# A change to a kernel

A Trainium2 kernel in raw Bass. Each change is traced through the code before it is run; then its result is given, and at the end why.

## The inputs

From the reference program:

~~~python
kernel_name = 'mk_conv_preact_d4_conv_nchw256_e988b3'
~~~

The reference program's inputs, by name, type and shape:

~~~text
x: float32 [4, 256, 64, 64]
L0_conv_conv_w: float32 [256, 256]
L0_conv_bn1_g: float32 [256]
L0_conv_bn1_b: float32 [256]
L0_conv_bn1_m: float32 [256]
L0_conv_bn1_v: float32 [256]
L0_conv_dw_w: float32 [256, 1, 3, 3]
L0_conv_dw_b: float32 [256]
L0_conv_dwbn_g: float32 [256]
L0_conv_dwbn_b: float32 [256]
L0_conv_dwbn_m: float32 [256]
L0_conv_dwbn_v: float32 [256]
L0_conv_off_w: float32 [72, 256]
L0_conv_off_b: float32 [72]
L0_conv_mask_w: float32 [36, 256]
L0_conv_mask_b: float32 [36]
L0_conv_inproj_w: float32 [256, 256]
L0_conv_inproj_b: float32 [256]
L0_conv_outproj_w: float32 [256, 256]
L0_conv_outproj_b: float32 [256]
L0_conv_bn2_g: float32 [256]
L0_conv_bn2_b: float32 [256]
L0_conv_bn2_m: float32 [256]
L0_conv_bn2_v: float32 [256]
L0_conv_se_down_w: float32 [64, 256]
L0_conv_se_down_b: float32 [64]
L0_conv_se_up_w: float32 [256, 64]
L0_conv_se_up_b: float32 [256]
L0_conv_fc1_w: float32 [1024, 256]
L0_conv_fc1_b: float32 [1024]
L0_conv_fc2_w: float32 [256, 1024]
L0_conv_fc2_b: float32 [256]
L1_conv_base_kernel: float32 [8, 32, 32, 3, 3]
L1_conv_ap_w1: float32 [64, 256]
L1_conv_ap_b1: float32 [64]
L1_conv_ap_w2: float32 [8, 64]
L1_conv_ap_b2: float32 [8]
L1_conv_meta_w1: float32 [64, 256]
L1_conv_meta_b1: float32 [64]
L1_conv_meta_w2: float32 [256, 64]
L1_conv_meta_b2: float32 [256]
L2_conv_w_qkv: float32 [1536, 256]
L2_conv_w_out: float32 [256, 512]
L2_conv_b_out: float32 [256]
L2_conv_gamma: float32 [256]
L2_conv_beta: float32 [256]
L3_conv_w_hw: float32 [64, 4, 3, 3]
L3_conv_b_hw: float32 [64]
L3_conv_s_hw: float32 []
L3_conv_w_w: float32 [64, 4, 1, 11]
L3_conv_b_w: float32 [64]
L3_conv_s_w: float32 []
L3_conv_w_h: float32 [64, 4, 11, 1]
L3_conv_b_h: float32 [64]
L3_conv_s_h: float32 []
~~~

## The kernel

This version passes the check below. Parts that the changes do not touch are left out, as marked.

~~~python
from contextlib import ExitStack
import concourse.bass as bass
from concourse import mybir
ALU = mybir.AluOpType
ACT = mybir.ActivationFunctionType
AX_X = mybir.AxisListType.X
F32 = mybir.dt.float32
F16 = mybir.dt.float16
U32 = mybir.dt.uint32
B, C, H, W = 4, 256, 64, 64
P = 128
KC = C // P
HW = H * W
CHUNK = 512
ROWS = CHUNK // W
CHUNKS = HW // CHUNK
PAIRS = CHUNKS // 2
SUBS = CHUNK // P
TILES = HW // P
G, K2 = 4, 9
GC = C // G
PTS = G * K2
CORNERS = 4
# ... lines 24 to 31 left out
MAGIC = 12582912.0
TAB_ROWS = W + HW
TAB_STORES = 2
YPITCH = W + 2
YPLANE = (H + 2) * YPITCH
SETS, SC = 4, 64
HALFP = HW // 2
L3_STEPS = 4
PAIR_ROWS = H // 2 // L3_STEPS
PH_PITCH, PH_SIZE = W, (H // 2 + 5) * W
PW_PITCH, PW_SIZE = W + 5, (H // 2) * (W + 5) + 16
PX_PITCH, PX_SIZE = W + 1, (H // 2 + 1) * (W + 1) + 8
IMG2 = 9 * 1024
L3_TAPS_H = [(d, 0) for d in range(-2, 4)]
L3_TAPS_W = [(0, dx) for dx in range(-5, 6)]
L3_TAPS_X = [(d, dx) for d in (0, 1) for dx in (-1, 0, 1)]
# ... lines 48 to 53 stand in the diff
        ("bn2_g", 2), ("bn2_b", 2), ("bn2_m", 2), ("bn2_v", 2),
        ("outproj_b", 2), ("fc1_b", 8), ("fc2_b", 2), ("se_down_b", 1), ("se_up_b", 2),
        ("ap_b1", 1), ("ap_b2", 2), ("meta_b1", 1), ("meta_b2", 2),
        ("b_out", 2), ("gamma", 2), ("beta", 2), ("l3_b", 4), ("l3_s", 3),
        ("inproj_row", 256), ("om_row", 3 * PTS), ("ident", P), ("gavg", P), ("gavg2", P), ("dw_taps", K2), ("tap_x", K2), ("tap_y", K2), ("tap_nx", K2),
        ("gx_base", PTS), ("gy_base", TILES * K2), ("g_base", PTS)]
# ... lines 60 to 64 left out
A_CONV, A_INP, A_OM, A_DW = 0, 512, 1024, 1024 + 2 * 3 * PTS
# ... lines 66 to 75 left out
R_SIZE = R_ME2 + C
# ... lines 77 to 81 left out
class Own:
    def __init__(self, eng, sem):
        self.eng, self.sem, self.n, self.at, self.k = eng, sem, 0, 0, 0
    def enter(self, it, per):
        self.at, self.per, self.k = it * per, per, 0
    def leave(self, times):
        assert self.k == self.per, (self.k, self.per)
        self.n += self.per * times
        self.at, self.k = 0, 0
    def link(self, ins):
        self.k += 1
        ins.then_inc(self.sem, 1)
        self.eng.wait_ge(self.sem, self.at + (self.n + self.k))
    def settle(self):
        self.n, self.k = self.n + self.k, 0
def network_kernel(nc, x, par, wa, wr, wf, wq, w3, out):
    ctx = ExitStack()
    with ctx:
# ... lines 100 to 104 left out
        def sem(name):
            if name not in sems:
                sems[name] = ctx.enter_context(nc.semaphore(name))
            return sems[name]
# ... lines 109 to 120 left out
        idx = sb("idx", [P, 2, TILES * PTS], U32)
        idx_stage = sb("idx_stage", [P, 2, 2 * PTS], U32)
        wt = sb("wt", [P, TILES * PTS * CORNERS])
        dbuf = sb("dbuf", [P, 4, C])
        img1 = sb("img1", [P, KC * HW])
        img2 = sb("img2", [P, IMG2])
        cb = sb("cb", [P, 4 * 1024])
# ... lines 128 to 130 left out
        PS = ctx.enter_context(nc.psum_tensor("PS", [P, 8, 512], F32))
        def v(name, k=None, rows=P):
            a, w = COL[name]
            return params[0:rows, a:a + w] if k is None else params[0:rows, a + k:a + k + 1]
# ... lines 135 to 141 left out
        eps_c, one_c, neg_one = small(1), small(1), small(1)
        bnv, bninv, bnsh = small(6), small(6), small(6)
        cb1 = small(2)
        rsum, xmean, s_hid, s_z, s_e, s_g, s_ga, s_gc = (small(2) for _ in range(8))
# ... lines 146 to 151 left out
        kmax, cmax, knew, kneg, kdif, kalpha, ksum, esum = (small(KH) for _ in range(8))
        qmax, qsum = small(32), small(32)
        pooled = small(2)
        o_mv, o_sd, o_rs = small(4), small(2), small(1)
        e_mv, e_ms, e_gm = small(8), small(8), small(8)
        e_sq, e_var, e_sd, e_s, e_t, e_s1 = (small(SETS) for _ in range(6))
# ... lines 158 to 167 stand in the diff
        def chunk_of(t, k, c):
            return seg(t, c * CHUNK + k * HW, CHUNK)
        def padded(k, c, dy, dx):
            return seg(img2, c * (ROWS * YPITCH) + (k * YPLANE + dy * YPITCH + dx), ROWS * YPITCH)\
                .rearrange("p (r x) -> p r x", x=YPITCH)[:, :, 0:W]
        x3 = [ring[:].rearrange("p g c -> p (g c)")[:, 0:KC * HW], img1[:]]
        SIZES = (PH_SIZE, PW_SIZE, PX_SIZE)
        FIRST = [sum(SIZES[:f]) for f in range(4)]
        padf = [img2[:, FIRST[f]:FIRST[f + 1]] for f in range(3)]
        hold = [[wb_sb[:, FIRST[f]:FIRST[f + 1]] for f in range(3)],
                [wt[:, FIRST[f]:FIRST[f + 1]] for f in range(2)] + [img2[:, FIRST[3]:FIRST[3] + PX_SIZE]]]
# ... lines 179 to 184 left out
        obuf = [cb[:, j * HALFP:(j + 1) * HALFP] for j in range(2)] \
            + [idx[:].rearrange("p j n -> p (j n)")[:, 0:HALFP].bitcast(F32)]
        PAD_FORM = ((PH_PITCH, 2, 0), (PW_PITCH, 0, 5), (PX_PITCH, 0, 1))
        def pair_rows(s, j, form, part, d, dx):
            pitch, top, left = PAD_FORM[form]
            return seg(pads[j][form][part], s * (PAIR_ROWS * pitch) + ((top + d) * pitch + left + dx), PAIR_ROWS * pitch)\
                .rearrange("p (r x) -> p r x", x=pitch)[:, :, 0:W]
        def interior(form, late=0):
            pitch, top, left = PAD_FORM[form]
            at = (top + late) * pitch + left
            return padf[form][:, at:at + H // 2 * pitch].rearrange("p (r x) -> p r x", x=pitch)[:, :, 0:W]
        def by_parity(ap):
            return ap.rearrange("p (two r x) -> p two r x", two=2, x=W)
        def from_rows(ap):
            return ap.rearrange("p (r two x) -> p two r x", two=2, x=W)
# ... lines 200 to 205 left out
        def done(eng, name, n):
            eng.wait_ge(sem(name), n + (START + 1))
# ... lines 208 to 212 left out
        store_sems = [f"{name}{h}" for name in ("y_stored", "t_stored", "o_stored") for h in range(2)] \
# ... lines 214 to 216 left out
        class Barrier:
            def __init__(self, eng, me):
                self.eng, self.me, self.n = eng, me, 0
            def __call__(self):
                self.n += 1
                if self.me == "sp":
                    self.eng.sem_inc(sem("sp_phase"), 1)
# ... lines 224 to 234 left out
        class Stream:
# ... lines 236 to 252 left out
            def extra(self, gi, after=None):
                t = self.taken.get(gi, 0)
                for g in range(G):
                    self.unit(gi, t, g, 0)
                if after:
                    after(gi, t, 1)
                self.taken[gi] = t + 1
            def rest(self, eng, gi, after=None):
                first = self.taken.get(gi, 0)
                if first < TILES:
                    with eng.Fori(0, TILES - first) as i:
                        for g in range(G):
                            self.unit(gi, i + first, g, 0)
                        if after:
                            after(gi, i + first, 1)
                self.taken[gi] = TILES
        @block.gpsimd
        def _(pool):
            def unit(b, t, g, stage, at):
                pool.wait_ge(sem("ring_free"), t * G + (b * TILES * G + g + 1))
                pool.sem_inc(sem("unit_begun"), 1)
                for p in range(K2):
                    nc.gpsimd.indirect_dma_start(
                        out=ring[:, g, p * CORNERS * GC:(p + 1) * CORNERS * GC], out_offset=None,
                        in_=tab[b], in_offset=bass.IndirectOffsetOnAxis(
                            ap=idx_stage[:, stage, at + g * K2 + p:at + g * K2 + p + 1], axis=0),
                    ).then_inc(sem(f"gathered{g}"), 16)
            def quad(b, i, last):
                for stage in range(2):
                    pool.wait_ge(sem("idx_staged"), i * 2 + (b * TILES // 2 + stage + 1))
                    for h in range(2):
                        t = i * 4 + (2 * stage + h)
                        for g in range(G):
                            if h == 1 and g == G - 1 and not (last and stage == 1):
                                pool.wait_ge(sem("ring_free"), t * G + (b * TILES * G + g + 1))
                                nc.gpsimd.tensor_copy(idx_stage[:, 1 - stage, :], seg(idx[:, b % 2, :], t * PTS + PTS, 2 * PTS))\
# ... lines 289 to 298 stand in the diff
            for name in two_deep:
                sp.sem_inc(sem(name), START)
            for name in ("cS", "cQT"):
                sp.sem_inc(sem(name), 1)
            sp.sem_inc(sem("ring_free"), G)
            barrier = Barrier(sp, "sp")
            loads = {"wa": 0, "wb": 0}
            def store_sums(b, first, n):
                for j in range(n):
                    t = first + j
                    sp.wait_ge(sem("ring_free"), t * G + ((b * TILES + 1) * G + G))
                    sp.dma_start(d_dram[b][bass.ds(t, 1)].rearrange("a p c -> (a p) c"), dbuf[:, j, :])\
                        .then_inc(sem("d_stored"), 16)
            stream = Stream(lambda *u: None)
            def load_indices(b):
                sp.dma_start(idx[:, b % 2, :], idx_dram[b]).then_inc(sem("idx_loaded"), 16)
            def load_weights(b):
                sp.dma_start(wt[:], w_dram[b]).then_inc(sem("wt_loaded"), 16)
# ... lines 317 to 319 left out
            def chunks(part, gi, body, last_body=None, sums_first=False):
                def turn(i, run, streaming=True):
                    if not sums_first:
                        run(i)
                    if gi is not None and streaming:
                        store_sums(gi, i * TURNS[part] + stream.taken.get(gi, 0), TURNS[part])
                    if sums_first:
                        run(i)
                turns = PAIRS - 1 if last_body else PAIRS
                with sp.Fori(0, turns) as i:
                    turn(i, body)
                if last_body:
                    turn(turns, last_body, part != "L2b")
                stream.ended(part, gi, turns if part == "L2b" else PAIRS)
            def A(b, gi):
                if b == 0:
                    sp.dma_start(params[:], par).then_inc(sem("par_loaded"), 16)
                for k in range(KC):
                    sp.dma_start(img1[:, k * HW:(k + 1) * HW], x_img[b][:, k, :]).then_inc(sem(f"x_loaded{k}"), 16)
                load_pack("wa", wa_sb, wa)
# ... lines 340 to 346 stand in the diff
                    pieces = [(t, first, slot) for t in tab for slot in range(2) for first in (slot * HW, slot * HW + W // 2)]
                    for (t, first, slot), name in zip(pieces, store_sems + ["pads_stored"] * (len(pieces) - len(store_sems))):
                        sp.dma_start(t.rearrange("(g r) (s c) -> s r g c", g=G, s=2)[slot][first:first + W // 2],
                                     dbuf[0:W // 2, 0, 0:GC].unsqueeze(1).to_broadcast([W // 2, G, GC])).then_inc(sem(name), 16)
                    for name in store_sems:
                        sp.wait_ge(sem(name), 16)
                    sp.wait_ge(sem("pads_stored"), 16 * (len(pieces) - len(store_sems)))
                barrier()
                def body(i):
                    for h in range(2):
                        n, c = i * 2 + (b * CHUNKS + h), i * 2 + h
                        done(sp, "aY", n)
# ... lines 359 to 361 left out
                    for h in range(2):
                        n, c = i * 2 + (b * CHUNKS + h), i * 2 + h
                        done(sp, "aXE", n)
                        rows_at = tab[b].rearrange("(g r) c -> r g c", g=G)
                        for slot in range(2):
                            sp.dma_start(rows_at[bass.ds(c * CHUNK + (1 - slot) * W, CHUNK)][:, :, slot * GC:(slot + 1) * GC]
                                         .rearrange("(p s) g c -> p s g c", s=SUBS),
# ... lines 369 to 384 stand in the diff
                if b == 1:
                    load_indices(b)
                if gi is not None:
                    stream.extra(gi, store_sums)
                barrier()
            def F(b, gi):
# ... lines 391 to 403 left out
                def f1_last(i):
                    sp.wait_ge(sem("d_stored"), 16 * B * TILES + 16)
                    f1(i)
                if b < B - 1:
                    chunks("F1", gi, f1)
                else:
                    assert stream.taken[gi] == TILES - PAIRS
                    sp.wait_ge(sem("d_stored"), 16 * (B * TILES - PAIRS) + 16)
                    chunks("F1", gi, f1, f1_last, sums_first=True)
# ... lines 413 to 432 left out
            def L2(b, gi):
# ... lines 434 to 468 left out
                for h in range(2):
                    sp.wait_ge(sem(f"o_stored{h}"), 64 * PAIRS * (b + 1) + 16)
# ... lines 471 to 482 left out
            def L3():
# ... lines 484 to 492 left out
                def store(b, q, first, n):
                    for par in range(2):
                        dst = out[b][q * SC:(q + 1) * SC].rearrange("c (r two) x -> two c r x", two=2)[par]
                        src = x3[b % 2][par * SC:(par + 1) * SC, q * HALFP + first * W:q * HALFP + (first + n) * W]
                        sp.dma_start(dst[:, first:first + n, :], rows(src)).then_inc(sem(f"out_stored{q}"), 16)
# ... lines 498 to 521 left out
            for phase, b, gi in plan:
                if phase == "REST":
# ... lines 524 to 526 left out
                    sp.wait_ge(sem("d_stored"), 16 * TILES * (gi + 1) + 16)
# ... lines 528 to 537 left out
        def _(pe):
# ... lines 539 to 549 left out
            def loop(body):
                with pe.Fori(0, PAIRS) as i:
                    body(i)
            def A(b):
# ... lines 554 to 593 left out
                def a2(i, last_pair=False):
                    for h in range(2):
                        n, c = i * 2 + (b * CHUNKS + h), i * 2 + h
                        if not last_pair:
                            done(pe, "dZ", n)
                            depthwise(c + 2, h)
                        done(pe, "dT", n)
                        room(pe, "dE", n)
                        for s in range(SUBS):
                            for k in range(KC):
                                last = mm(PS[:, 4 + h, s * 3 * PTS:(s + 1) * 3 * PTS],
                                          ych[h][:, k * CHUNK + s * P:k * CHUNK + (s + 1) * P],
                                          om[:, k * 3 * PTS:(k + 1) * 3 * PTS], k == 0, k == KC - 1)
                        last.then_inc(sem("dO"), 1)
# ... lines 608 to 614 left out
            def F(b):
# ... lines 616 to 654 left out
                def f2(i):
                    for h in range(2):
                        n, c = i * 2 + (b * CHUNKS + h), i * 2 + h
                        def up(q):
                            room(pe, "gZ", n * 4 + q)
                            for j in range(2):
                                for k in range(KC):
                                    at = k * 4 * C + (2 * q + j) * P
# ... lines 663 to 665 left out
                        def down(q):
# ... lines 667 to 670 left out
                            for j in range(2):
                                for oc in range(KC):
                                    at = (2 * q + j) * C + oc * P
# ... lines 674 to 686 left out
            def L1(b):
# ... lines 688 to 702 left out
                def l1(i):
                    for h in range(2):
                        n, c = i * 2 + (b * CHUNKS + h), i * 2 + h
                        room(pe, "lX", n)
                        for k in range(KC):
                            for tap in range(K2):
                                at = R_SIZE + (k * K2 + tap) * P
# ... lines 710 to 714 left out
            def L2(b):
# ... lines 716 to 733 left out
                def la(i, last_pair=False):
                    for h in range(2):
# ... lines 736 to 780 left out
                        for half in range(2):
                            if not final:
                                pe.wait_ge(sem("cE"), n * 2 + (3 + half))
# ... lines 784 to 823 left out
            def L3():
# ... lines 825 to 828 left out
                def convolve(b, half, form):
# ... lines 830 to 832 left out
                    with pe.Fori(0, 2) as i:
                        if b or half:
                            pe.wait_ge(sem("eX"), i + (b * 12 + half * 6 + form * 2 - 5))
# ... lines 836 to 859 left out
        def _(act):
            barrier = Barrier(act, "act")
            count = {"gn": 0}
            def A_(o, i, f, **kw):
                return nc.scalar.activation(o, i, f, **kw)
            def loop(func, body):
                nc.scalar.preload_act_table(func)
                with act.Fori(0, PAIRS) as i:
                    body(i)
            def deviation():
                count["gn"] += 1
                act.wait_ge(sem("gn_var"), count["gn"])
                A_(gsd, gvar, ACT.Sqrt, bias=eps_c).then_inc(sem("gn_sd"), 1)
            def A(b):
                if b == 0:
                    act.wait_ge(sem("bn_var"), 1)
                    A_(bnv, bnv, ACT.Sqrt, bias=eps_c).then_inc(sem("bn_sd"), 1)
                deviation()
                barrier()
                def a1(i):
                    for h in range(2):
                        n = i * 2 + (b * CHUNKS + h)
                        m = i + b * PAIRS
                        done(act, "aC", n)
# ... lines 884 to 886 left out
                        for oc in range(KC):
                            last = A_(ych[h][:, oc * CHUNK:(oc + 1) * CHUNK], PS[:, 2 * h + oc, :], ACT.Identity,
                                      bias=cb1[:, oc:oc + 1], scale=bninv[:, oc:oc + 1])
                        last.then_inc(sem("aZ"), 1)
                    for h in range(2):
                        n, c = i * 2 + (b * CHUNKS + h), i * 2 + h
                        done(act, "aY", n)
# ... lines 894 to 896 left out
                loop(ACT.Identity, a1)
                barrier()
                for h in range(2):
                    act.wait_ge(sem(f"y_stored{h}"), 16 * KC * PAIRS * (b + 1) + 16)
                def a2(i):
                    for h in range(2):
                        n = i * 2 + (b * CHUNKS + h)
                        done(act, "dD", n)
                        room(act, "dO", n)
                        A_(ych[h][:, 0:CHUNK], PS[:, 2 * h, :], ACT.Identity, bias=bnsh[:, 2:3], scale=bninv[:, 2:3])
# ... lines 907 to 927 stand in the diff
                    for h in range(2):
                        n = i * 2 + (b * CHUNKS + h)
                        done(act, "fT", n)
                        room(act, "fO", n)
                        A_(i2[4 + h], PS[:, 2 * h:2 * h + 2, :].rearrange("p k n -> p (k n)"), ACT.Copy)\
                            .then_inc(sem("fC"), 1)
                    for h in range(2):
                        n, c = i * 2 + (b * CHUNKS + h), i * 2 + h
                        done(act, "fR", n)
                        for k in range(KC):
                            A_(chunk_of(img1, k, c), chunk_of(img1, k, c), ACT.Identity,
                               accum_out=seg(rsums, c + k * CHUNKS, 1))
                loop(ACT.Identity, f1)
                barrier()
                act.wait_ge(sem("se_z"), b + 1)
                A_(s_e, s_z, ACT.Exp, scale=-1.0).then_inc(sem("se_exp"), 1)
                barrier()
                def f2(i):
                    for h in range(2):
                        n = i * 2 + (b * CHUNKS + h)
                        for q in range(4):
                            done(act, "gH", n * 4 + q)
                            room(act, "gB", n * 4 + q)
                            for j in range(2):
                                last = A_(i2[4 + q % 2][:, j * CHUNK:(j + 1) * CHUNK], PS[:, 2 * (q % 2) + j, :], ACT.Identity,
                                          bias=fb[:, 2 * q + j:2 * q + j + 1])
                            last.then_inc(sem("gZ"), 1)
                loop(ACT.Identity, f2)
                barrier()
            def L1(b):
# ... lines 958 to 960 left out
                A_(mz, mz, ACT.Exp, scale=-1.0).then_inc(sem("l1_tanh"), 1)
# ... lines 962 to 976 left out
            def L2(b):
# ... lines 978 to 980 left out
                def normalised(c, h):
                    for k in range(KC):
                        last = A_(i2[h][:, k * CHUNK:(k + 1) * CHUNK], chunk_of(img1, k, c), ACT.Identity,
                                  bias=gn_t[:, k:k + 1], scale=gn_s[:, k:k + 1])
                    last.then_inc(sem("cXN"), 1)
                def exponentials(n):
                    act.wait_ge(sem("cS"), n + 1)
                    for half in range(2):
                        act.wait_ge(sem("cM"), n * 2 + (1 + half))
# ... lines 990 to 994 left out
                def la(i, last_pair=False):
                    for h in range(2):
                        n, c = i * 2 + (b * CHUNKS + h), i * 2 + h
                        act.wait_ge(sem("cX"), n + 1)
                        A_(cb[:, 0:SUBS * C], PS[:, 0:2, :].rearrange("p a n -> p (a n)"), ACT.Copy).then_inc(sem("cXT"), 1)
                        for s in range(SUBS):
# ... lines 1001 to 1003 left out
                            if s < 2:
                                act.wait_ge(sem("cQs"), n * 2 + (1 + s))
                                A_(QS[:, s * 1024:(s + 1) * 1024], QS[:, s * 1024:(s + 1) * 1024], ACT.Exp).then_inc(sem("cQe"), 1)
# ... lines 1007 to 1011 left out
                        for half in range(2):
                            act.wait_ge(sem("cQT"), n * 2 + (2 + half))
# ... lines 1014 to 1042 left out
            def L3():
                act.wait_ge(sem("o_var"), 1)
                A_(o_sd, o_mv.rearrange("p (k s) -> p s k", s=2)[:, 1, :], ACT.Sqrt, bias=eps_c).then_inc(sem("o_sd_ready"), 1)
                act.wait_ge(sem("o_bn_biased"), 1)
                def scaled(b):
                    for q in range(SETS):
                        m = b * SETS + q
                        act.wait_ge(sem(f"e_o{m % OBUFS}"), 16 * (m // OBUFS + 1))
                        at = q % 2 * KC + q // 2
                        A_(obuf[m % OBUFS], obuf[m % OBUFS], ACT.Identity, bias=obn4[:, SETS + at:SETS + at + 1], scale=obn4[:, at:at + 1])\
                            .then_inc(sem("eB"), 1)
                def normalised(b):
                    act.wait_ge(sem("e_var_ready"), b + 1)
                    A_(e_sd, e_var, ACT.Sqrt, bias=eps_c).then_inc(sem("e_sd_ready"), 1)
# ... lines 1057 to 1086 left out
        def _(dve):
            vec = nc.vector
            barrier = Barrier(dve, "dve")
            own = Own(dve, sem("dve_own"))
# ... lines 1091 to 1095 left out
            def unit(b, t, g, j):
                dve.wait_ge(sem(f"gathered{g}"), t * (16 * K2) + 16 * K2 * (b * TILES + 1))
                n = K2 * CORNERS // PARTS
                for part in range(PARTS):
                    rg = ring[:, g, part * n * GC:(part + 1) * n * GC].rearrange("p (k c) -> p k c", c=GC)
                    weights = seg(wt, t * (PTS * CORNERS) + (g * PARTS + part) * n, n)
                    last = vec.tensor_tensor(rg, rg, weights.unsqueeze(2).to_broadcast([P, n, GC]), ALU.mult)
                last.then_inc(sem("weighted"), 1)
                dve.wait_ge(sem("weighted"), t * G + (b * TILES * G + g + 1))
                if g == 0:
                    dve.wait_ge(sem("d_stored"), t * 16 + (16 * b * TILES + 16 - 16 * j))
                vec.tensor_reduce(dbuf[:, j, g * GC:(g + 1) * GC], ring[:, g, :].rearrange("p (k c) -> p c k", c=GC),
                                  AX_X, ALU.add).then_inc(sem("ring_free"), 1)
            stream = Stream(unit)
            def chunks(part, gi, per, body, last_body=None, sums_first=False):
                if gi is not None:
                    dve.wait_ge(sem("wt_loaded"), 16 * (gi + 1))
                turns = PAIRS - 1 if last_body else PAIRS
                own.settle()
                with dve.Fori(0, turns) as i:
                    own.enter(i, per)
                    stream.begin(part, gi, i)
                    if sums_first:
                        stream.finish()
                    body(i)
                    stream.finish()
                own.leave(turns)
                if last_body:
                    stream.begin(part, None if part == "L2b" else gi, turns)
                    last_body(turns)
                    stream.finish()
                stream.ended(part, gi, turns if part == "L2b" else PAIRS)
# ... lines 1128 to 1157 left out
            def clear_borders():
                for k in range(KC):
                    pl = img2[:, k * YPLANE:(k + 1) * YPLANE]
# ... lines 1161 to 1163 left out
            def setup():
                vec.memset(dbuf[:, 0, :], 0.0).then_inc(sem("zeros"), 1)
                vec.memset(eps_c, EPS)
                vec.memset(one_c, 1.0)
                vec.memset(neg_one, -1.0)
                dve.wait_ge(sem("par_loaded"), 16)
                for j, nm in enumerate(("bn1", "dwbn", "bn2")):
# ... lines 1171 to 1173 left out
                link(vec.reciprocal(bninv, bnv))
                for j, nm in enumerate(("bn1", "dwbn", "bn2")):
                    last = vec.tensor_tensor(bninv[:, 2 * j:2 * j + 2], bninv[:, 2 * j:2 * j + 2], v(nm + "_g"), ALU.mult)
                link(last)
                for j, nm in enumerate(("bn1", "dwbn", "bn2")):
                    last = vec.tensor_tensor(bnsh[:, 2 * j:2 * j + 2], bninv[:, 2 * j:2 * j + 2], v(nm + "_m"), ALU.mult)
                link(last)
                for j, nm in enumerate(("bn1", "dwbn", "bn2")):
                    last = vec.tensor_tensor(bnsh[:, 2 * j:2 * j + 2], v(nm + "_b"), bnsh[:, 2 * j:2 * j + 2], ALU.subtract)
                link(last)
                link(vec.tensor_tensor(gsq[:, 0:2], bninv[:, 2:4], v("dw_b"), ALU.mult))
                link(vec.tensor_tensor(bnsh[:, 2:4], bnsh[:, 2:4], gsq[:, 0:2], ALU.add))
            def A(b, gi):
                if b == 0:
                    setup()
# ... lines 1189 to 1197 stand in the diff
                dve.wait_ge(sem("a_bias"), b + 1)
                link(vec.tensor_tensor(cb1, PS[:, 6, 0:2], bninv[:, 0:2], ALU.mult))
                vec.tensor_tensor(cb1, cb1, bnsh[:, 0:2], ALU.add)
                for k in range(KC):
                    w_ = wa_sb[:, A_CONV + k * C:A_CONV + (k + 1) * C]
                    last = vec.tensor_scalar(w_, w_, gn_s[:, k:k + 1], None, ALU.mult)
                link(last)
                barrier()
                def a1(i):
                    for h in range(2):
                        n = i * 2 + (b * CHUNKS + h)
                        stream.give(1, 4)
                        done(dve, "aZ", n)
                        leaky(ych[h], ych[h]).then_inc(sem("aY"), 1)
                    for h in range(2):
                        n, m = i * 2 + (b * CHUNKS + h), i + b * PAIRS
                        done(dve, "aX", n)
                        dve.wait_ge(sem(f"t_stored{h}"), m * (16 * TAB_STORES) + 16)
                        vec.tensor_tensor(xpt[h].rearrange("p (s c) -> p s c", s=SUBS),
                                          PS[:, 4 + 2 * h:6 + 2 * h, :].rearrange("p a (s c) -> p (a s) c", s=2),
                                          v("inproj_row").unsqueeze(1).to_broadcast([P, SUBS, C]), ALU.add)\
                            .then_inc(sem("aXE"), 1)
                chunks("A1", gi, 0, a1)
                barrier()
                OM = img1[:, 0:TILES * 3 * PTS]
                def depthwise(i, streaming=True):
                    for tap in range(K2):
                        w_ = v("dw_taps", tap)
                        for h in range(2):
                            acc, src = rows(dwacc[h]), padded(1, i * 2 + h, tap // 3, tap % 3)
# ... lines 1228 to 1233 left out
                        if streaming and tap % 4 == 3:
                            stream.give(1, 16)
                    last.then_inc(sem("dW"), 1)
                def a2(i, last_pair=False):
                    for h in range(2):
                        n = i * 2 + (b * CHUNKS + h)
                        done(dve, "dZ", n)
                        leaky(ych[h], ych[h]).then_inc(sem("dT"), 1)
                        stream.give(1, 16)
                    if not last_pair:
                        depthwise(i + 1)
                    for h in range(2):
                        n, c = i * 2 + (b * CHUNKS + h), i * 2 + h
                        done(dve, "dO", n)
                        vec.tensor_tensor(seg(OM, c * (SUBS * 3 * PTS), SUBS * 3 * PTS).rearrange("p (s c) -> p s c", s=SUBS),
# ... lines 1249 to 1316 stand in the diff
                    for h in range(2):
                        n, m, c = i * 2 + (b * CHUNKS + h), i + b * PAIRS, i * 2 + h
                        stream.give(1, 4)
                        done(dve, "fO", n)
                        dve.wait_ge(sem(f"fY{h}"), m * 16 + 16)
                        for oc in range(KC):
                            last = vec.scalar_tensor_tensor(out=chunk_of(img1, oc, c), in0=PS[:, 4 + 2 * h + oc, :],
# ... lines 1324 to 1327 left out
                        stream.give(1, 4)
                chunks("F1", gi, 0, f1, sums_first=b == B - 1)
# ... lines 1330 to 1332 left out
                link(vec.tensor_reduce(rsum, rsums.rearrange("p (k c) -> p k c", k=KC), AX_X, ALU.add))
# ... lines 1334 to 1343 left out
                link(vec.reciprocal(s_g, s_g))
# ... lines 1345 to 1455 left out
            def L2(b, gi):
# ... lines 1457 to 1466 left out
                def maximum(n):
                    for half in range(2):
                        s2 = slice(2 * half, 2 * half + 2)
                        dve.wait_ge(sem("cK"), n * 2 + (1 + half))
# ... lines 1471 to 1474 left out
                        dve.wait_ge(sem("cM"), n * 2 + (1 + half))
                        last = vec.tensor_copy(kmax[:, s2], knew[:, s2])
                    link(last)
                def la(i, last_pair=False):
                    for h in range(2):
                        n = i * 2 + (b * CHUNKS + h)
                        for half in range(2):
                            q3 = PS[:, 2 - 2 * half:4 - 2 * half, :].rearrange("p s (a d) -> p (s a) d", d=DH)
                            mx = qmax[:, half * 16:(half + 1) * 16]
                            dve.wait_ge(sem("cQ"), n * 2 + (1 + half))
                            link(vec.tensor_reduce(mx, q3, AX_X, ALU.max))
                            dve.wait_ge(sem("cQT"), n * 2 + 1)
                            vec.tensor_tensor(QS[:, half * 1024:(half + 1) * 1024].rearrange("p (a d) -> p a d", d=DH), q3,
                                              mx.unsqueeze(2).to_broadcast([P, 16, DH]), ALU.subtract).then_inc(sem("cQs"), 1)
# ... lines 1489 to 1493 left out
                        vec.tensor_tensor(qs3, qs3, qsum.unsqueeze(2).to_broadcast([P, 32, DH]), ALU.mult).then_inc(sem("cQn"), 1)
# ... lines 1495 to 1535 left out
            def quantise():
                loaded("wa")
                at = 0
# ... lines 1539 to 1546 left out
            def L3():
# ... lines 1548 to 1556 left out
                vec.tensor_tensor(o_sh, v("beta"), o_sh, ALU.subtract).then_inc(sem("o_bn_ready"), 1)
                vec.memset(img2[:, 0:FIRST[3]], 0.0).then_inc(sem("e_cleared"), 1)
                bias = v("l3_b")
                dve.wait_ge(sem("o_bn_moved"), 64)
                shift = obn4[:, SETS:].rearrange("p (j k) -> p j k", j=2)
                vec.tensor_tensor(shift, shift, bias.rearrange("p (k j) -> p j k", j=2), ALU.add).then_inc(sem("o_bn_biased"), 1)
# ... lines 1563 to 1595 left out
                def finish(b, half, form):
                    for i in range(2):
                        k = b * 12 + half * 6 + form * 2 + i
                        dve.wait_ge(sem("eC"), k + 1)
                        at = (form + 1) * HALFP + (half * 2 + i) * CHUNK
# ... lines 1601 to 1729 left out
~~~

## The check

Each version is built for the chip and then run in the instruction-level simulator with its race detector on. The run must end, and the outputs must be finite and agree with the reference within bounds. A version can fail by a data race, a semaphore race, a deadlock, NaN or inf, wrong values, a read of memory that it has not written, or a refusal by the build. The simulator fills memory that was never written with NaN and refuses most reads of bytes that still belong to an earlier tile.

## Change 1, to the kernel above

~~~diff
--- before.py
+++ after.py
@@ -48,6 +48,7 @@
 L3_TAPS = len(L3_TAPS_H) + len(L3_TAPS_W) + len(L3_TAPS_X)
 START = 2
 OBUFS = 3
+HALF = TILES // 2
 PARTS = 4
 VECS = [("bn1_g", 2), ("bn1_b", 2), ("bn1_m", 2), ("bn1_v", 2),
         ("dwbn_g", 2), ("dwbn_b", 2), ("dwbn_m", 2), ("dwbn_v", 2), ("dw_b", 2),
@@ -158,10 +159,22 @@
         o_bn = small(2 * KC)
         obn4 = small(2 * SETS)
         assert used[0] <= 496, used[0]
+        def count_of(b, half):
+            return 1 + half if b == 0 else b + 2
+        def terms(b, half):
+            if b == 0:
+                n = HALF * PTS
+                slots = [img1[:, TILES * 3 * PTS + j * n:TILES * 3 * PTS + (j + 1) * n] for j in range(8)]
+                at = TILES * 3 * PTS + 8 * n
+                return slots, [img1[:, at + j * HALF * G:at + (j + 1) * HALF * G] for j in range(2)]
+            n = TILES * PTS
+            return [img1[:, 3456 + j * n:3456 + (j + 1) * n] for j in range(4)] \
+                + [img2[:, 4608 + j * n:4608 + (j + 1) * n] for j in range(4)], \
+                [cb[:, j * TILES * G:(j + 1) * TILES * G] for j in range(2)]
         coef = cb[:, 0:KC * K2 * K2]
         ych = [cb[:, h * 1024:(h + 1) * 1024] for h in range(2)]
         xpt = [cb[:, (2 + h) * 1024:(3 + h) * 1024] for h in range(2)]
-        dwacc = [img1[:, TILES * 3 * PTS + h * CHUNK:TILES * 3 * PTS + (h + 1) * CHUNK] for h in range(2)]
+        dwacc = [PS[:, 2 * h + 1, :] for h in range(2)]
         i2 = [img2[:, j * 1024:(j + 1) * 1024] for j in range(9)]
         def seg(t, start, n):
             return t[:, bass.ds(start, n)]
@@ -289,10 +302,21 @@
                                     .then_inc(sem("idx_staged"), 1)
                             unit(b, t, g, stage, h * PTS)
             for b in range(B):
-                pool.wait_ge(sem("idx_loaded"), 16 * (b + 1))
+                if b == 0:
+                    for h in range(2):
+                        pool.wait_ge(sem(f"t_stored{h}"), 16 * TAB_STORES * PAIRS + 16)
+                    pool.wait_ge(sem("idx_made"), 1)
+                else:
+                    pool.wait_ge(sem("idx_loaded"), 16 * (b + 1))
                 nc.gpsimd.tensor_copy(idx_stage[:, 0, :], idx[:, b % 2, 0:2 * PTS]).then_inc(sem("idx_staged"), 1)
-                with pool.Fori(0, TILES // 4 - 1) as i:
-                    quad(b, i, False)
+                first = 0
+                if b == 0:
+                    first = HALF // 4 - 1
+                    with pool.Fori(0, first) as i:
+                        quad(b, i, False)
+                    pool.wait_ge(sem("idx_loaded"), 16)
+                with pool.Fori(0, TILES // 4 - 1 - first) as i:
+                    quad(b, i + first, False)
                 quad(b, TILES // 4 - 1, True)
         @block.sync
         def _(sp):
@@ -340,7 +364,7 @@
                 if b == B - 1:
                     load_pack("wb", wb_sb, wf)
                 if gi is not None:
-                    for _ in range(1 if b == B - 1 else 2):
+                    for _ in range(B - 1 - b):
                         stream.extra(gi, store_sums)
                 if b == 0:
                     sp.wait_ge(sem("zeros"), 1)
@@ -369,16 +393,20 @@
                                          xpt[h].rearrange("p (s g c) -> p s g c", s=SUBS, g=G)).then_inc(sem(f"t_stored{h}"), 16)
                 chunks("A1", gi, body)
                 barrier()
-                chunks("A2", gi, lambda i: None)
+                if gi is not None:
+                    chunks("A2", gi, lambda i: None)
                 for h in range(2):
                     sp.wait_ge(sem(f"y_stored{h}"), 16 * KC * PAIRS * (b + 1) + 16)
                     sp.wait_ge(sem(f"t_stored{h}"), 16 * TAB_STORES * PAIRS * (b + 1) + 16)
-                barrier()
                 if b == 0:
+                    for _ in range(2):
+                        stream.extra(0, store_sums)
+                    barrier()
                     barrier()
                     return
-                sp.wait_ge(sem("idx_made"), b + 1)
-                sp.wait_ge(sem("w_made"), b + 1)
+                barrier()
+                sp.wait_ge(sem("idx_made"), count_of(b, 1))
+                sp.wait_ge(sem("w_made"), count_of(b, 1))
                 sp.dma_start(w_dram[b], img2[:, 0:TILES * PTS * CORNERS]).then_inc(sem("w_stored"), 16)
                 sp.dma_start(idx_dram[b], img1[:, 0:TILES * PTS].bitcast(U32)).then_inc(sem("w_stored"), 16)
                 sp.wait_ge(sem("w_stored"), 32 * b)
@@ -907,21 +935,32 @@
                         act.wait_ge(sem("dW"), i + (b * PAIRS + 1))
                         A_(ych[h][:, CHUNK:], dwacc[h], ACT.Identity, bias=bnsh[:, 3:4], scale=bninv[:, 3:4])\
                             .then_inc(sem("dZ"), 1)
-                loop(ACT.Identity, a2)
-                barrier()
-                T = lambda j: img1[:, 3456 + j * 1152:3456 + (j + 1) * 1152] if j < 4 else \
-                    img2[:, 4608 + (j - 4) * 1152:4608 + (j - 3) * 1152]
-                act.wait_ge(sem("dx_dy"), b + 1)
-                A_(T(2), T(0), ACT.Abs, bias=neg_one)
-                A_(T(3), T(1), ACT.Abs, bias=neg_one)
-                A_(T(0), T(0), ACT.Abs)
-                A_(T(1), T(1), ACT.Abs).then_inc(sem("act_own"), 1)
-                act.wait_ge(sem("act_own"), b * 1 + 1)
-                for j in (0, 1, 2, 3):
-                    last = A_(T(j), T(j), ACT.Relu, bias=one_c, scale=-1.0)
-                last.then_inc(sem("hats"), 1)
-                act.wait_ge(sem("logit_less"), b + 1)
-                A_(T(6), T(6), ACT.Exp).then_inc(sem("mask_exp"), 1)
+                def hats(half):
+                    t_, _ = terms(b, half)
+                    nth = count_of(b, half)
+                    act.wait_ge(sem("dx_dy"), nth)
+                    A_(t_[2], t_[0], ACT.Abs, bias=neg_one)
+                    A_(t_[3], t_[1], ACT.Abs, bias=neg_one)
+                    A_(t_[0], t_[0], ACT.Abs)
+                    A_(t_[1], t_[1], ACT.Abs).then_inc(sem("act_own"), 1)
+                    act.wait_ge(sem("act_own"), nth)
+                    for j in (0, 1, 2, 3):
+                        last = A_(t_[j], t_[j], ACT.Relu, bias=one_c, scale=-1.0)
+                    last.then_inc(sem("hats"), 1)
+                    act.wait_ge(sem("logit_less"), nth)
+                    A_(t_[6], t_[6], ACT.Exp).then_inc(sem("mask_exp"), 1)
+                if b == 0:
+                    nc.scalar.preload_act_table(ACT.Identity)
+                    with act.Fori(0, PAIRS // 2) as i:
+                        a2(i)
+                    hats(0)
+                    for i in range(PAIRS // 2, PAIRS):
+                        a2(i)
+                    barrier()
+                else:
+                    loop(ACT.Identity, a2)
+                    barrier()
+                hats(1)
                 barrier()
             def F(b):
                 def f1(i):
@@ -1189,9 +1228,10 @@
                 clear_borders()
                 if gi is not None:
                     dve.wait_ge(sem("wt_loaded"), 16 * (gi + 1))
-                    stream.extra(gi)
+                    if b < B - 1:
+                        stream.extra(gi)
                 image_stats(b)
-                if gi is not None and b < B - 1:
+                if b == 1:
                     stream.extra(gi)
                 moments_from(stats)
                 loaded("wa")
@@ -1249,68 +1289,87 @@
                                           PS[:, 4 + h, 0:SUBS * 3 * PTS].rearrange("p (s c) -> p s c", s=SUBS),
                                           v("om_row").unsqueeze(1).to_broadcast([P, SUBS, 3 * PTS]), ALU.add)\
                             .then_inc(sem("dE"), 1)
+                OM3 = OM.rearrange("p (t c) -> p t c", c=3 * PTS)
+                def index(half):
+                    t0, n = (half * HALF, HALF) if b == 0 else (0, TILES)
+                    t_, (top, scale) = terms(b, half)
+                    nth = count_of(b, half)
+                    ox, oy, ml = (OM3[:, t0:t0 + n, j * PTS:(j + 1) * PTS] for j in range(3))
+                    tp = lambda a: a.rearrange("p (t c) -> p t c", c=PTS)
+                    t4 = lambda a: a.rearrange("p (t g k) -> p t g k", g=G, k=K2)
+                    g3 = lambda a: a.rearrange("p (t g) -> p t g", g=G)
+                    part = slice(t0 * PTS, (t0 + n) * PTS)
+                    def less_maximum():
+                        ml4 = ml.rearrange("p t (g k) -> p t g k", k=K2)
+                        link(vec.tensor_reduce(g3(top), ml4, AX_X, ALU.max))
+                        vec.tensor_tensor(t4(t_[6]), ml4, g3(top).unsqueeze(3).to_broadcast([P, n, G, K2]), ALU.subtract)\
+                            .then_inc(sem("logit_less"), 1)
+                    if b:
+                        less_maximum()
+                    vec.tensor_tensor(tp(t_[0]), ox, v("gx_base").unsqueeze(1).to_broadcast([P, n, PTS]), ALU.add)
+                    link(vec.tensor_tensor(t4(t_[1]), oy.rearrange("p t (g k) -> p t g k", k=K2),
+                                           v("gy_base").rearrange("p (t k) -> p t k", k=K2)[:, t0:t0 + n, :].unsqueeze(2)
+                                           .to_broadcast([P, n, G, K2]), ALU.add))
+                    for a, t in ((0, 4), (1, 5)):
+                        last = vec.tensor_scalar(t_[t], t_[a], 0.0, float(W - 2), ALU.max, ALU.min)
+                    link(last)
+                    for t in (4, 5):
+                        last = vec.tensor_scalar(t_[t], t_[t], -0.5, MAGIC, ALU.add, ALU.add)
+                    link(last)
+                    for t in (4, 5):
+                        last = vec.tensor_scalar(t_[t], t_[t], -MAGIC, None, ALU.add)
+                    link(last)
+                    for a, t in ((0, 4), (1, 5)):
+                        last = vec.tensor_tensor(t_[a], t_[a], t_[t], ALU.subtract)
+                    last.then_inc(sem("dx_dy"), 1)
+                    link(vec.scalar_tensor_tensor(out=t_[7], in0=t_[5], scalar=float(W), in1=t_[4], op0=ALU.mult, op1=ALU.add))
+                    made = idx[:, 0, part] if b == 0 else img1[:, 0:TILES * PTS].bitcast(U32)
+                    vec.tensor_tensor(tp(made), tp(t_[7]), v("g_base").unsqueeze(1).to_broadcast([P, n, PTS]), ALU.add)\
+                        .then_inc(sem("idx_made"), 1)
+                    if b == 0:
+                        if half == 1:
+                            dve.wait_ge(sem("idx_made"), 2)
+                            dve.sem_inc(sem("idx_loaded"), 16)
+                        less_maximum()
+                    if gi is not None or half == 1:
+                        stream.extra(gi or 0)
+                    dve.wait_ge(sem("mask_exp"), nth)
+                    link(vec.tensor_reduce(g3(top), t4(t_[6]), AX_X, ALU.add))
+                    link(vec.reciprocal(scale, top))
+                    link(vec.tensor_tensor(t4(t_[6]), t4(t_[6]), g3(scale).unsqueeze(3).to_broadcast([P, n, G, K2]), ALU.mult))
+                    dve.wait_ge(sem("hats"), nth)
+                    vec.tensor_tensor(t_[4], t_[1], t_[6], ALU.mult)
+                    link(vec.tensor_tensor(t_[5], t_[3], t_[6], ALU.mult))
+                    Wt = (wt[:, t0 * PTS * CORNERS:(t0 + n) * PTS * CORNERS] if b == 0 else img2[:, 0:4608])\
+                        .rearrange("p (n j) -> p j n", j=CORNERS)
+                    for j, (my, wx) in enumerate(((4, 0), (5, 0), (4, 2), (5, 2))):
+                        last = vec.tensor_tensor(Wt[:, j, :], t_[my], t_[wx], ALU.mult)
+                    last.then_inc(sem("w_made"), 1)
+                    if b == 0:
+                        dve.wait_ge(sem("w_made"), nth)
                 depthwise(0, False)
+                if b == 0:
+                    own.settle()
+                    with dve.Fori(0, PAIRS // 2) as i:
+                        own.enter(i, K2 - 1)
+                        a2(i)
+                    own.leave(PAIRS // 2)
+                    index(0)
+                    a2(PAIRS // 2)
+                    stream.unit(0, 0, 0, 0)
+                    a2(PAIRS // 2 + 1, True)
+                    for g in range(1, G):
+                        stream.unit(0, 0, g, 0)
+                    stream.taken[0] = 1
+                    index(1)
+                    barrier()
+                    dve.sem_inc(sem("wt_loaded"), 16)
+                    barrier()
+                    return
                 chunks("A2", gi, K2 - 1, a2, lambda i: a2(i, True))
                 barrier()
-                T = lambda j: img1[:, 3456 + j * 1152:3456 + (j + 1) * 1152] if j < 4 else \
-                    img2[:, 4608 + (j - 4) * 1152:4608 + (j - 3) * 1152]
-                om3 = OM.rearrange("p (t c) -> p t c", c=3 * PTS)
-                ox, oy, ml = (om3[:, :, j * PTS:(j + 1) * PTS] for j in range(3))
-                tp = lambda a: a.rearrange("p (t c) -> p t c", c=PTS)
-                t9 = lambda a: a.rearrange("p (t k) -> p t k", k=K2)
-                def less_maximum():
-                    link(vec.tensor_reduce(stats8(0), ml4(ml), AX_X, ALU.max))
-                    vec.tensor_tensor(t9(T(6)).rearrange("p (t g) k -> p t g k", g=G), ml4(ml),
-                                      stats8(0).unsqueeze(3).to_broadcast([P, TILES, G, K2]), ALU.subtract)\
-                        .then_inc(sem("logit_less"), 1)
-                if b:
-                    less_maximum()
-                vec.tensor_tensor(tp(T(0)), ox, v("gx_base").unsqueeze(1).to_broadcast([P, TILES, PTS]), ALU.add)
-                link(vec.tensor_tensor(T(1).rearrange("p (t g k) -> p t g k", g=G, k=K2), oy.rearrange("p t (g k) -> p t g k", k=K2),
-                                       v("gy_base").rearrange("p (t k) -> p t k", k=K2).unsqueeze(2).to_broadcast([P, TILES, G, K2]),
-                                       ALU.add))
-                for a, t in ((0, 4), (1, 5)):
-                    last = vec.tensor_scalar(T(t), T(a), 0.0, float(W - 2), ALU.max, ALU.min)
-                link(last)
-                for t in (4, 5):
-                    last = vec.tensor_scalar(T(t), T(t), -0.5, MAGIC, ALU.add, ALU.add)
-                link(last)
-                for t in (4, 5):
-                    last = vec.tensor_scalar(T(t), T(t), -MAGIC, None, ALU.add)
-                link(last)
-                for a, t in ((0, 4), (1, 5)):
-                    last = vec.tensor_tensor(T(a), T(a), T(t), ALU.subtract)
-                last.then_inc(sem("dx_dy"), 1)
-                link(vec.scalar_tensor_tensor(out=T(7), in0=T(5), scalar=float(W), in1=T(4), op0=ALU.mult, op1=ALU.add))
-                made = idx[:, 0, :] if b == 0 else img1[:, 0:TILES * PTS].bitcast(U32)
-                vec.tensor_tensor(tp(made), tp(T(7)), v("g_base").unsqueeze(1).to_broadcast([P, TILES, PTS]), ALU.add)\
-                    .then_inc(sem("idx_made"), 1)
-                if b == 0:
-                    dve.wait_ge(sem("idx_made"), 1)
-                    dve.sem_inc(sem("idx_loaded"), 16)
-                    less_maximum()
-                else:
-                    stream.extra(gi)
-                dve.wait_ge(sem("mask_exp"), b + 1)
-                link(vec.tensor_reduce(stats8(0), T(6).rearrange("p (t g k) -> p t g k", g=G, k=K2), AX_X, ALU.add))
-                link(vec.reciprocal(stats8(1), stats8(0)))
-                link(vec.tensor_tensor(T(6).rearrange("p (t g k) -> p t g k", g=G, k=K2), T(6).rearrange("p (t g k) -> p t g k", g=G, k=K2),
-                                       stats8(1).unsqueeze(3).to_broadcast([P, TILES, G, K2]), ALU.mult))
-                dve.wait_ge(sem("hats"), b + 1)
-                vec.tensor_tensor(T(4), T(1), T(6), ALU.mult)
-                link(vec.tensor_tensor(T(5), T(3), T(6), ALU.mult))
-                Wt = (wt[:] if b == 0 else img2[:, 0:4608]).rearrange("p (n j) -> p j n", j=CORNERS)
-                for j, (my, wx) in enumerate(((4, 0), (5, 0), (4, 2), (5, 2))):
-                    last = vec.tensor_tensor(Wt[:, j, :], T(my), T(wx), ALU.mult)
-                last.then_inc(sem("w_made"), 1)
-                if b == 0:
-                    dve.wait_ge(sem("w_made"), 1)
-                    dve.sem_inc(sem("wt_loaded"), 16)
-                barrier()
-            def stats8(j):
-                return cb[:, j * 128:(j + 1) * 128].rearrange("p (t g) -> p t g", g=G)
-            def ml4(ml):
-                return ml.rearrange("p t (g k) -> p t g k", k=K2)
+                index(1)
+                barrier()
             def F(b, gi):
                 loaded("wb")
                 def f1(i):
~~~

### Trace

1. The hunks, in order.
- `HALF = TILES // 2` = 16.
- `count_of` and `terms` are added. `dwacc` moves from img1 to `PS[:, 2 * h + 1, :]`, banks 1 and 3.
- Pool, image 0: waits on `t_stored0/1` and `idx_made`, three quads, then `idx_loaded`, then the other quads.
- SP: the leading extras become `range(B - 1 - b)`. Image 0 skips the A2 chunks and stores two tiles' sums before its two barriers. The `idx_made` and `w_made` counts change.
- ACT: `hats(half)`. For image 0, `hats(0)` stands between two halves of a2, then the rest of a2, `barrier()`, `hats(1)`, `barrier()`.
- DVE extras: one if b < 3, one more if b == 1.
- DVE: `index(half)`. Image 0 runs index(0), the remaining a2 turns, unit 0, index(1), `barrier()`, `sem_inc` on `wt_loaded`, `barrier()`.

2. Space in `terms`, b = 0. TILES*3*PTS = 3456 and n = 16*36 = 576. Eight slots end at 3456 + 4608 = 8064, and two stretches of 64 end at 8192 = KC*HW. This exactly fills img1. OM occupies 0..3456, so there is no overlap. img2 stays untouched, as it must while depthwise still reads it. For b > 0, n = 1152: 3456 + 4608 = 8064 in img1 and 4608 + 4608 = 9216 = IMG2.

3. `dwacc` in PSUM. ACT reads `PS[:, 2 * h, :]` (banks 0, 2) for the PE half and banks 1, 3 for the DVE half; om uses banks 4 and 5. Could DVE and ACT meet in bank 1 or 3? ACT waits on `dW` before reading. DVE does `done(dve, "dZ", n)` for both h before `depthwise(i + 1)`. The accesses alternate. The Trainium skill's PSUM page allows DVE fp32 writes but only one PSUM tensor input per instruction; the source is `padded(...)` in img2, so the accumulator would be the single PSUM operand. The arithmetic lines 1228 to 1233 are left out.

4. Pool, image 0. `first = HALF // 4 - 1` = 3. Quads 0..2 handle tiles 0..11. The last prefetch of quad 2 has t = 11 and copies tiles 12 and 13, inside index half 0. Quad 3 has t = 15 and prefetches tiles 16 and 17 from half 1, but `pool.wait_ge(sem("idx_loaded"), 16)` stands before it. DVE raises that after `idx_made` reaches 2. The second loop gives quads 3..6 and the last is 7, so all eight run.

5. Table readiness. The pool waits for 16*2*4 + 16 = 144 on each `t_stored`. The initial 16 comes from the pad stores and the other 128 from the four pairs' two stores. The SP waited for all pads before issuing those stores, so the whole of `tab[0]` is ordered before the gathers.

6. Early units. Unit (0,0) needs `gathered0` at 144. The pool needs `ring_free` ≥ 1 and the SP seeded 4. `wt` for tiles 0..15 is covered by `dve.wait_ge(sem("w_made"), nth)` with nth = 1. After four groups `ring_free` = 8, and SP's `store_sums(0, 0, 1)` waits for 0*4 + 4 + 4 = 8. Tile 1 in index(1) waits for `d_stored` ≥ 32. If the first 16 came from the pads (the rest of `store_sems` is left out), the tile 0 store supplies the next 16. SP's second store waits for 12, which tile 1 gives. Taken counts are 2 on both engines.

7. Extras for b ≥ 1. SP: 2, 1, 0. DVE: b = 1 gives 2, b = 2 gives 1, b = 3 gives 0. Each has one more at the end of A. The counts agree. `TURNS` and the plan are left out, so the totals per stream cannot be formed.

8. First half of image 0 on ACT and DVE. DVE runs turns 0 and 1, then index(0), raising `dx_dy` to 1. ACT runs turns 0 and 1, then `hats(0)` with nth = 1. `less_maximum` raises `logit_less` to 1, ACT raises `mask_exp` and `hats`, and DVE goes on. DVE's turns 2 and 3 are then matched by ACT's `for i in range(PAIRS // 2, PAIRS)`. No cycle here.

9. Second half: does ACT reach `hats(1)`? DVE runs `index(1)`, which raises `dx_dy` to 2 and `logit_less` to 2, does tile 1, then stops at `dve.wait_ge(sem("mask_exp"), nth)` with nth = count_of(0, 1) = 2. Its next `barrier()` comes after index(1) returns. The sole source of the second `mask_exp` is `A_(t_[6], t_[6], ACT.Exp).then_inc(sem("mask_exp"), 1)` in `hats(1)`. On ACT for b = 0, the text after the last a2 turn is `barrier()`, and only then `hats(1)`.

10. Does anything pair the barriers differently? Both engines carry two after a2. In the old text DVE had `chunks("A2", ...)`, `barrier()`, the index work, `barrier()`, so ACT's first barrier met DVE's before the index work. Now DVE's counterpart comes after index(1). ACT waits at it for DVE's arrival, while DVE waits for `mask_exp` = 2, which ACT gives only past it. The SP arrives: its two stores need only tiles 0 and 1, which precede the `mask_exp` wait. That does not help, since DVE is the missing party.

11. What rests on unseen lines: the body of `Barrier.__call__` is left out beyond its own count and the SP's increment of `sp_phase`. If ACT's barrier waits for DVE's arrival, as the name and the paired calls on SP, ACT and DVE indicate, the cycle is closed on every schedule. Only a barrier in which ACT does not wait for DVE would escape.

12. For b > 0 the order is sound: DVE does `barrier()` then `index(1)`, and ACT does `barrier()` then `hats(1)`. `act_own`, `hats` and `mask_exp` reach 3, 4, 5 by `count_of`.

13. Weighing: the PSUM accumulators, the split index and the early gathers close on their waits. The one fault is the crossed barrier in image 0: DVE waits for `mask_exp` 2 before its barrier and ACT produces it after the same barrier. It comes in the first image, before any output is stored, and does not depend on timing. The forecast is a deadlock in A(0).

Verdict before the run: it deadlocks (chance of passing: 9 in 100).

### Result

The version failed with a data race.

~~~text
RaceCondition: Single-core race (core 0)
READ(img1) without proper synchronization with prior op WRITE(img1) which is DVE instruction #133, but this READ is only synchronized with DVE instructions through #130.
Prior Instruction I-18194 : DVE TensorTensor out=[dt.float32@img1_set:R[DVE_tmp_18199][[8192, 128], [1, 432]]] in=[dt.float32@PS_set+2048:[[4096, 128], [1, 432]], dt.float32@params_set+316:[[1204, 128], [0, 4], [1, 108]]] op=AluOpType.add  update:S[dE]++1
Current Instruction I-18213 : DVE TensorTensor out=[dt.float32@img1_set+3456:[[8192, 128], [1, 576]]] in=[dt.float32@img1_set:[[8192, 128], [108, 16], [1, 36]], dt.float32@params_set+844:[[1204, 128], [0, 16], [1, 36]]] op=AluOpType.add 
~~~

## Trying a fix

The current instruction, I-18213, is `index(0)` reading `ox` from `OM` into slot 0 at 3456. The prior, I-18194, is `a2`'s add into `OM`, DVE #133; the read is synchronized only through #130. Before the change a `barrier()` lay between the A2 turns and these reads. Image 0 now calls `index(0)` straight after the `Fori`, and nothing there waits on `dE`; program order on DVE does not make a write visible. `index(1)` has the same gap after turns 2 and 3. The repair can supply `dE` waits for chunk 3 and chunk 7; a barrier would stall unfinished engines. Steps 9 and 10 also name a crossed barrier that would follow: ACT must run `hats(1)` first. Moving DVE's barrier instead would block SP, whose second `stream.extra` needs tile 1 from `index(1)`.

~~~diff
--- before.py
+++ after.py
@@ -957,9 +957,10 @@
                     for i in range(PAIRS // 2, PAIRS):
                         a2(i)
+                    hats(1)
                     barrier()
                 else:
                     loop(ACT.Identity, a2)
                     barrier()
-                hats(1)
+                    hats(1)
                 barrier()
             def F(b):
@@ -1355,4 +1356,5 @@
                         a2(i)
                     own.leave(PAIRS // 2)
+                    done(dve, "dE", CHUNKS // 2 - 1)
                     index(0)
                     a2(PAIRS // 2)
@@ -1362,4 +1364,5 @@
                         stream.unit(0, 0, g, 0)
                     stream.taken[0] = 1
+                    done(dve, "dE", CHUNKS - 1)
                     index(1)
                     barrier()
~~~

With `dE` likely seeded by `START`, as `room(pe, "dE", n)` suggests, the waits are for 6 and 10: exactly two seeds plus four or eight adds. Both halves of `OM` are then complete before they are read. ACT gives `mask_exp` 2 before its barrier, so DVE reaches its own, with two barriers still on each. The risk is a wrong seed, or another race in the early gathers or in hidden lines. A pass is more likely than not. Chance of passing: 77 in 100.

The patched version passed the check.

The run confirms the two waits and the moved `hats(1)` together, not on a chip; no hunk was tested alone. The patch cures the race and keeps the early index. "`index(1)` has the same gap" is false: after `a2(PAIRS // 2 + 1, True)` the units' waits on `weighted` already order those writes, so the second `done` is redundant. The seed of `dE` and the waits inside `Barrier` are guesses at left-out lines.

## Why change 1 failed

Rule, from the Trainium skill's VectorE page: program order and the DRAIN do not make a same-engine read-after-write safe. Before the change `barrier()` protected these lines. On the branch of image 0, `if b:` also skips the linked reduce that would come ahead of the `ox` read.

That page measured stale data in a tile's tail and found one intervening op enough. Here the h = 1 add stands between the named pair, and that directly preceding write ends past the `ox` columns, so harm on a chip is unclear (not run).

For the second fault, the rule is that an engine must not hold back behind a barrier what another engine needs before it can arrive there.

The trace in hindsight. Step 8 is where the race was missed. It followed `dx_dy`, `logit_less` and `mask_exp` and wrote "No cycle here", which holds for the waits, but it never asked what orders the `OM` writes before `index(0)` reads them. Step 2 treated `OM` only as space, and step 13 said, falsely, that the split index closes on its waits.

Steps 9 to 11 found a second fault, the crossed barrier. The message does not show it, because `index(0)` runs before it. The patched version no longer has it, since `hats(1)` stands before `barrier()` for image 0. No run shows the hang, and it rests on the left-out body of `Barrier`. Step 13's claim that this was "the one fault" was false, and so was the forecast of a deadlock as the result. The counts rechecked in steps 2, 4, 5 and 6 hold.

To carry over. When a change moves work ahead of a barrier, list every buffer that work reads or writes, and find what now orders each access, on the branch actually taken. For a read of what the same engine wrote, look for a semaphore wait or an explicit drain (as in `barrier()`), not program order.
